# Gated cross-attention block with quantised projections and a SwiGLU feed-forward

A Trainium2 kernel in raw Bass, and a series of changes to it. Each change is traced through the code, then its result is given.

The kernel runs four batches: `body` is emitted for batch 0, for a `Fori` loop over batches 1 and 2, and for batch 3. TensorE makes the `A` products (scales, transposes, queries, keys, values), then the scores of 32 units in four head groups, then the `D` products of the output projection and feed-forward. ScalarE takes exponentials and high halves, VectorE takes row maxima, low halves and normalisations, and GpSimd splits the next context, rounds the feed-forward weights in 36 steps and computes inverse deviations. The sync queue stacks query and key halves into three slots of `qst` and `kst` and loads `xs` and `xres`. Semaphore counts order the queues against one another; the weight rounding is a two-slot exchange in which `w_magnitudes` on VectorE feeds GpSimd through `w_magnitude` and is released through `w_done` and `w_loaded`.

## The inputs

The reference program's inputs, by name, type and shape:

~~~text
x: float32 [4, 512, 512]
ctx_2048: float32 [4, 1024, 512]
g_xattn: float32 [1]
g_ffn: float32 [1]
L0_xattn_wq: float32 [512, 512]
L0_xattn_bq: float32 [512]
L0_xattn_wkv: float32 [1024, 512]
L0_xattn_bkv: float32 [1024]
L0_xattn_wp: float32 [512, 512]
L0_xattn_bp: float32 [512]
L0_ffn_gate_w: float32 [512, 1536]
L0_ffn_up_w: float32 [512, 1536]
L0_ffn_down_w: float32 [1536, 512]
L0_ffn_gate_scale: float32 [1536]
L0_ffn_up_scale: float32 [1536]
L0_ffn_down_scale: float32 [512]
~~~

## The kernel

This version passes the check below. Parts that the changes do not touch are left out, as marked.

~~~python
from contextlib import ExitStack
import numpy as np
import concourse.bass as bass
from concourse import mybir
ALU = mybir.AluOpType
ACT = mybir.ActivationFunctionType
AX = mybir.AxisListType
F32 = mybir.dt.float32
F16 = mybir.dt.float16
BF16 = mybir.dt.bfloat16
U16 = mybir.dt.uint16
P = 128
B, N, C = 4, 512, 512
M = 1024
H, DH = 16, 32
F = 1536
HG = P // DH
G = H // HG
CT, NT, MT, FT = C // P, N // P, M // P, F // P
SCALE = 1.0 / float(np.sqrt(DH))
EPS = 1e-5
ROUND = 1.5 * 2.0 ** 23
CMAX = 60000.0
A_RING = (5, 6, 7, 0, 1, 2)
A_SEQ = ["SX"] + [f"XT{c}" for c in range(CT)] + [f"Q{c}" for c in range(CT)] + [f"K{n}" for n in range(8)]
A_SEQ0 = A_SEQ[9:] + A_SEQ[:9] + [f"V{m}" for m in range(MT)]
HI_SEQ = [n for n in A_SEQ if n[0] in "QK"]
HI_SEQ0 = [n for n in A_SEQ0 if n[0] in "QK"]
D_SEQ_LAST = (["DEN"] + [f"O{t}" for t in range(NT)] + [f"OQT{c}" for c in range(CT)]
              + [f"PROJ{t}" for t in range(NT)] + [f"X2T{c}" for c in range(CT)]
              + [f"GU{i}" for i in range(2 * FT)] + [f"DOWN{t}" for t in range(NT)])
D_SEQ = (["V0"] + D_SEQ_LAST[0:5] + ["V1", "V2", "V3"] + D_SEQ_LAST[5:9] + ["V4"] + D_SEQ_LAST[9:13]
         + ["V5", "V6", "V7"] + D_SEQ_LAST[13:])
PIECES0 = {"V5": 4, "V6": 6, "V7": 6}
PIECES = {"K5": 4, "K6": 4, "K7": 5}
S_RING = (0, 1, 2)
M_RING = (3, 4)
M_GROUP = HG * NT * 2 + 1
M_USES = G * M_GROUP
O_BANKS, DEN_BANK = (5, 6), 7
UNITS = G * MT
MAX_PLAN = (6, 6, 5, 5, 5, 5, 0, 0)
SHIFT_UNIT = 6
P_SLOTS = 8
SLOTS = (0, 1, 2, 0)
CTX_CHUNK = 256
CHUNKS = M // CTX_CHUNK
WCH = 512
W_STEPS = 3 * (C * F // P // WCH)
STACK_DMAS = 6 * HG
DVE_WQ = 26
DVE_SETUP = 55
DVE_STEPS = 48
def a_base(b, first):
    return 0 if first else b * len(A_SEQ) + MT
def a_count(b, first, name):
    return a_base(b, first) + (A_SEQ0 if first else A_SEQ).index(name) + 1
def a_bank(first, name):
    return A_RING[(A_SEQ0 if first else A_SEQ).index(name) % len(A_RING)]
def hi_count(b, first, name):
    return b * len(HI_SEQ) + (HI_SEQ0 if first else HI_SEQ).index(name) + 1
def by_dve(name):
    return name[:2] not in ("OQ", "GU")
D_FREES = sum(map(by_dve, D_SEQ))
def d_full_count(b, last, name):
    return b * len(D_SEQ) + (D_SEQ_LAST if last else D_SEQ).index(name) + 1
def d_free_count(b, last, name):
    seq = D_SEQ_LAST if last else D_SEQ
    return b * D_FREES + sum(map(by_dve, seq[:seq.index(name) + 1]))
def d_bank(last, name):
    return (D_SEQ_LAST if last else D_SEQ).index(name) % 8
def pieces_of(first, name):
    plan, seq = (PIECES0, A_SEQ0) if first else (PIECES, A_SEQ)
    done = 0
    for n in seq:
        if n == name:
            return range(done, done + plan.get(n, 0))
        done += plan.get(n, 0)
    return range(done, M_GROUP - 1)
def unit_pieces(t):
    return range(sum(MAX_PLAN[:t]), sum(MAX_PLAN[:t + 1]))
class Steps:
    def __init__(self, eng, sem, per):
        self.eng, self.sem, self.per, self.n, self.b = eng, sem, per, 0, 0
    def batch(self, b):
        assert self.n in (0, self.per), self.n
        self.b, self.n = b, 0
    def mark(self, ins):
        ins.then_inc(self.sem, 1)
        self.n += 1
        return self.n
    def wait(self, n):
        self.eng.wait_ge(self.sem, self.b * self.per + n)
def build(nc, ctxT, x, wq, wkvT, wp, gate_w, up_w, down_w, bqT, bkT, bv, bp, gsT, usT, ds,
          g_x, g_f, out):
    with ExitStack() as ctx:
        def sb(name, shape, dt=F32):
            return ctx.enter_context(nc.sbuf_tensor(name, shape, dt))
        def sem(name):
            return ctx.enter_context(nc.semaphore(name))
        ps = ctx.enter_context(nc.psum_tensor("ps", [P, 8, 512], F32))
# ... lines 102 to 194 left out
        d_full, d_free, x2_hi, silu_done, fu_ready, f_hi, f_ready = (
            sem("d_full"), sem("d_free"), sem("x2_hi"), sem("silu_done"), sem("fu_ready"),
            sem("f_hi"), sem("f_ready"))
        def bank(n, rows=P, dt=F32):
            v = ps[0:rows, n, :]
            return v if dt == F32 else v.bitcast(dt)
        w_steps = []
        for src, dst in ((gate_w, w_gate), (up_w, w_up)):
            s = src.rearrange("(c p) f -> p c f", p=P)
            for c in range(CT):
                for k in range(F // WCH):
                    w_steps.append((s[:, c, k * WCH:(k + 1) * WCH], dst[:, c, k * WCH:(k + 1) * WCH]))
        s = down_w.rearrange("(c p) f -> p c f", p=P)
        for c in range(FT):
            w_steps.append((s[:, c, :], w_down[:, c, :]))
        assert len(w_steps) == W_STEPS
        block = ctx.enter_context(nc.Block())
        def batches(eng, body):
            body(0, True, False)
            with eng.Fori(1, B - 1) as b:
                body(b, False, False)
            body(B - 1, False, True)
        @block.sync
        def _(sp):
            wkv_rows = wkvT.rearrange("(c p) o -> p c o", p=P)
            sp.dma_start(wkst[:, :, 0:C], wkv_rows[:, :, 0:C]).then_inc(wk_in, 16)
            sp.dma_start(cst[:, :, :], ctxT[0].rearrange("(c p) m -> p c m", p=P)).then_inc(c0_in, 16)
            sp.dma_start(xs, x[0].rearrange("(t p) c -> p t c", p=P)).then_inc(xs_in, 16)
            sp.dma_start(wst, wq.rearrange("(t p) c -> p t c", p=P)).then_inc(wq_in, 16)
            sp.dma_start(wkst[:, :, C:2 * C], wkv_rows[:, :, C:2 * C]).then_inc(wv_in, 16)
            for dst, src in ((bk_c[:, :], bkT), (bq_c[:, :], bqT), (gs_c[:, :], gsT), (us_c[:, :], usT),
                             (bv_bc[:, :], bv.partition_broadcast(P)), (bp_bc[:, :], bp.partition_broadcast(P)),
                             (ds_bc[:, :], ds.partition_broadcast(P)),
                             (g_c[:, 0:1], g_x.partition_broadcast(P)), (g_c[:, 1:2], g_f.partition_broadcast(P))):
                sp.dma_start(dst, src).then_inc(consts_in, 16)
            sp.wait_ge(dve_setup, DVE_WQ)
            sp.dma_start(wst, wp.rearrange("(t p) c -> p t c", p=P)).then_inc(wp_in, 16)
            def body(b, first, last):
                def stack(dst_of, pairs, g):
                    for dst4, src in enumerate(pairs):
                        for j in range(HG):
                            sp.dma_start(dst_of[dst4 * DH:(dst4 + 1) * DH, SLOTS[g], j, :],
                                         src[j * DH:(j + 1) * DH, g, :]).then_inc(stack_in[SLOTS[g]], 16)
                for g in range(G):
                    if g == G - 1:
                        sp.wait_ge(s_full, (b * G + 1) * MT * HG)
                    else:
                        sp.wait_ge(a_free, a_count(b, first, f"Q{g}"))
                    stack(qst, (qhi, qlo, qhi), g)
                    if g < G - 1 and not first:
                        sp.wait_ge(a_free, a_count(b, first, f"K{2 * g + 1}"))
                    stack(kst, (khi, khi, klo), g)
                    if g == 0:
                        if not first:
                            sp.wait_ge(stored, b * 16)
                        sp.dma_start(xres[:, :, :], x[b].rearrange("(t p) c -> p t c", p=P)).then_inc(x_in, 16)
                if not last:
                    sp.wait_ge(s_full, (b + 1) * UNITS * HG)
                    sp.dma_start(xs, x[1:][b].rearrange("(t p) c -> p t c", p=P)).then_inc(xs_in, 16)
                sp.wait_ge(x_done, b * NT + NT)
                sp.dma_start(out[b].rearrange("(t p) c -> p t c", p=P), xres[:, :, :]).then_inc(stored, 16)
            batches(sp, body)
            sp.wait_ge(stored, B * 16)
        @block.gpsimd
        def _(pool):
            nc.gpsimd.memset(identf[:, :], 0.0).then_inc(pool_setup, 1)
            nc.gpsimd.memset(esel[:, :, :], 0.0).then_inc(pool_setup, 1)
            nc.gpsimd.memset(zero[:, :], 0.0).then_inc(pool_setup, 1)
            pool.wait_ge(pool_setup, 1)
            nc.gpsimd.affine_select(out=identf[:, :], in_=identf[:, :], compare_op=ALU.not_equal, fill=1.0,
                                    base=0, pattern=[[-1, P]], channel_multiplier=1).then_inc(pool_setup, 1)
            nc.gpsimd.memset(onesf[:, :], 1.0).then_inc(pool_setup, 1)
            nc.gpsimd.memset(mhalf[:, :], -0.5).then_inc(pool_setup, 1)
            pool.wait_ge(pool_setup, 4)
            nc.gpsimd.tensor_copy(identb[:, :], identf[:, :]).then_inc(pool_setup, 1)
            def load_ctx(b, c):
                pool.dma_start(cf[:, :, :], ctxT[b].rearrange("(c p) m -> p c m", p=P)[
                    :, :, c * CTX_CHUNK:(c + 1) * CTX_CHUNK]).then_inc(ctx_in, 16)
            def split_ctx(b, c):
                n = (b - 1) * CHUNKS + c + 1
                pool.wait_ge(ctx_in, n * 16)
                cols = slice(c * CTX_CHUNK, (c + 1) * CTX_CHUNK)
                nc.gpsimd.tensor_tensor(ctx_hi[:, :, cols], cf[:, :, :],
                                        zero[:, 0:1].unsqueeze(2).broadcast_to([P, CT, CTX_CHUNK]),
                                        ALU.add).then_inc(ctx_hi_done, 1)
                pool.wait_ge(ctx_hi_done, n)
                nc.gpsimd.tensor_tensor(ctx_lo[:, :, cols], cf[:, :, :], ctx_hi[:, :, cols],
                                        ALU.subtract).then_inc(ctx_ready, 1)
                pool.wait_ge(ctx_ready, n)
            def inverse_deviation(n):
                pool.wait_ge(var_ready, n)
                nc.gpsimd.tensor_tensor(rstd[:, :], mv[:, :, 1], mhalf[:, :], ALU.pow).then_inc(rstd_ready, 1)
            def w_load(k):
                pool.dma_start(w_in[:, k % 2, :], w_steps[k][0]).then_inc(w_loaded[k % 2], 16)
            pool.wait_ge(pool_setup, 7)
            inverse_deviation(1)
            pool.wait_ge(rstd_ready, 1)
            nc.gpsimd.memset(kst[96:97, :, :, :], 1.0).then_inc(rows_set, 1)
            pool.wait_ge(rows_set, 1)
            for g in range(G):
                nc.gpsimd.memset(esel[:, g, g:g + 1], 1.0).then_inc(rows_set, 1)
            pool.wait_ge(pe_setup, 3)
            pool.wait_ge(dve_setup, DVE_SETUP)
            def body(b, first, last):
                if first:
                    w_load(0)
                    w_load(1)
                    pool.wait_ge(act_setup, 2)
                pool.wait_ge(x_in, (b + 1) * 16)
                for t in range(NT):
                    nc.gpsimd.tensor_tensor(xres[:, t, :], xres[:, t, :], bp_bc[:, :], ALU.add).then_inc(x_biased, 1)
                if first:
                    for k in range(W_STEPS):
                        pool.wait_ge(w_magnitude, k + 1)
                        nc.gpsimd.tensor_tensor(w_in[:, k % 2, :], w_in[:, k % 2, :], w_mag[:, k % 2, :],
                                                ALU.add).then_inc(w_step, 1)
                        pool.wait_ge(w_step, k + 1)
                        nc.gpsimd.tensor_tensor(w_steps[k][1], w_in[:, k % 2, :], w_mag[:, k % 2, :],
                                                ALU.subtract).then_inc(w_done, 1)
                        if k + 2 < W_STEPS:
                            pool.wait_ge(w_done, k + 1)
                            w_load(k + 2)
                if not last:
                    pool.wait_ge(a_full, a_base(b, first) + len(A_SEQ0 if first else A_SEQ))
                    for c in range(CHUNKS):
                        load_ctx(b + 1, c)
                        split_ctx(b + 1, c)
                inverse_deviation(b * 2 + 2)
                for i in range(FT):
                    pool.wait_ge(f_hi, b * FT + i + 1)
                    nc.gpsimd.tensor_tensor(f2[:, 1, i, :], fus[:, i % 2, :], f2[:, 0, i, :],
                                            ALU.subtract).then_inc(f_ready, 1)
                    if i == 1 and not last:
                        inverse_deviation(b * 2 + 3)
            batches(pool, body)
        @block.scalar
        def _(act):
            act.wait_ge(wk_in, 16)
            for c in range(CT):
                nc.scalar.copy(wkv_hi[:, c, 0:C], wkst[:, c, 0:C]).then_inc(split_hi, 1)
            act.wait_ge(c0_in, 16)
            for c in range(CT):
                nc.scalar.copy(ctx_hi[:, c, :], cst[:, c, :]).then_inc(split_hi, 1)
            act.wait_ge(wv_in, 16)
            for c in range(CT):
                nc.scalar.copy(wkv_hi[:, c, C:2 * C], wkst[:, c, C:2 * C]).then_inc(split_hi, 1)
            act.wait_ge(consts_in, 9 * 16)
            nc.scalar.activation(tg_c[:, :], g_c[:, :], ACT.Tanh).then_inc(act_setup, 1)
            act.wait_ge(act_setup, 1)
            nc.scalar.activation(bp_bc[:, :], bp_bc[:, :], ACT.Copy, scale=tg_c[:, 0:1]).then_inc(act_setup, 1)
            nc.scalar.activation(ds_bc[:, :], ds_bc[:, :], ACT.Copy, scale=tg_c[:, 1:2]).then_inc(act_setup, 1)
            def halves(b, first, names):
                for name in names:
                    if name[0] == "Q":
                        ct = int(name[1:])
                        act.wait_ge(qt_ready, b * CT + ct + 1)
                        nc.scalar.activation(qhi[:, ct, :], qt[:, ct % 2, :], ACT.Identity,
                                             bias=bq_c[:, ct:ct + 1]).then_inc(a_hi, 1)
                    else:
                        ct, half = divmod(int(name[1:]), 2)
                        act.wait_ge(a_full, a_count(b, first, name))
                        nc.scalar.activation(khi[:, ct, half * 512:(half + 1) * 512], bank(a_bank(first, name)),
                                             ACT.Identity, bias=bk_c[:, ct:ct + 1]).then_inc(a_hi, 1)
            halves(0, True, HI_SEQ0[:8])
            def send_shifts(b, g):
                act.wait_ge(crow_ready, b * G + g + 1)
                act.dma_start(qst[96:97, SLOTS[g], :, :], crow[0:HG, g % 2, :]).then_inc(shift_in, 16)
            def body(b, first, last):
                halves(b, first, HI_SEQ0[8:] if first else HI_SEQ)
                if first:
                    act.wait_ge(pe_setup, 3)
                    nc.scalar.activation(swp_bc[:, :], bank(4), ACT.Copy, scale=tg_c[:, 0:1]).then_inc(act_setup, 1)
                send_shifts(b, 0)
                for u in range(UNITS):
                    g, t = divmod(u, MT)
                    if u >= 2:
                        act.wait_ge(p_used, b * UNITS + u - 1)
                    for j in range(HG):
                        i = u * HG + j
                        act.wait_ge(s_full, b * UNITS * HG + i + 1)
                        nc.scalar.activation(prob[:, i % P_SLOTS, :], bank(S_RING[i % 3]), ACT.Exp,
                                             scale=SCALE).then_inc(exp_done, 1)
                    if t == 1 and g > 0:
                        act.wait_ge(o_full, b * G + g)
                        nc.scalar.copy(oT[:, g - 1, :], bank(O_BANKS[(g - 1) % 2])).then_inc(o_out, 1)
                    if t == SHIFT_UNIT and g + 1 < G:
                        send_shifts(b, g + 1)
                act.wait_ge(p_used, (b + 1) * UNITS)
                nc.scalar.copy(denT, bank(DEN_BANK)).then_inc(den_out, 1)
                nc.scalar.copy(oT[:, G - 1, :], bank(O_BANKS[(G - 1) % 2])).then_inc(o_out, 1)
                for t in range(NT):
                    act.wait_ge(oy_ready, b * NT + t + 1)
                    nc.scalar.activation(oq[:, t, :], onrm[:, t, :], ACT.Copy, bias=-ROUND).then_inc(oq_ready, 1)
                for c in range(CT):
                    act.wait_ge(d_full, d_full_count(b, last, f"OQT{c}"))
                    nc.scalar.copy(xqT[:, c, :], bank(d_bank(last, f"OQT{c}"), dt=BF16)[:, 0:N]).then_inc(oqt_copied, 1)
                for c in range(CT):
                    act.wait_ge(d_full, d_full_count(b, last, f"X2T{c}"))
                    nc.scalar.copy(x2T[:, 0, c, :], bank(d_bank(last, f"X2T{c}"))).then_inc(x2_hi, 1)
                def f_split(i):
                    act.wait_ge(fu_ready, b * FT + i + 1)
                    nc.scalar.copy(f2[:, 0, i, :], fus[:, i % 2, :]).then_inc(f_hi, 1)
                for i in range(FT):
                    name = f"GU{2 * i}"
                    act.wait_ge(d_full, d_full_count(b, last, name))
                    if i >= 2:
                        act.wait_ge(fu_ready, b * FT + i - 1)
                    nc.scalar.activation(tmp[:, i % 2, :], bank(d_bank(last, name)), ACT.Silu,
                                         scale=gs_c[:, i:i + 1]).then_inc(silu_done, 1)
                    if i >= 1:
                        f_split(i - 1)
                f_split(FT - 1)
            batches(act, body)
        @block.vector
        def _(dve):
            step = Steps(dve, dve_step, DVE_STEPS)
            setup = [0]
            def chain(ins, wait=True):
                ins.then_inc(dve_setup, 1)
                setup[0] += 1
                if wait:
                    dve.wait_ge(dve_setup, setup[0])
            def quantise_weight(dst_scale):
                tiles = range(CT)
                for t in tiles:
                    chain(nc.vector.tensor_reduce(small[:, t:t + 1], wst[:, t, :], AX.X, ALU.max,
                                                  apply_absolute_value=True), t == CT - 1)
                chain(nc.vector.tensor_scalar(dst_scale[:, :], small[:, 0:CT], 1.0 / 127.0, 1e-8, ALU.mult, ALU.max))
                chain(nc.vector.reciprocal(small[:, CT:2 * CT], dst_scale[:, :]))
                for t in tiles:
                    w = wst[:, t, :]
                    chain(nc.vector.tensor_scalar(w, w, small[:, CT + t:CT + t + 1], 127.0, ALU.mult, ALU.min))
                    chain(nc.vector.tensor_scalar(w, w, -127.0, ROUND, ALU.max, ALU.add))
                    chain(nc.vector.tensor_scalar(wrows[:, t, :], w, -ROUND, None, ALU.add), t == CT - 1)
            def scales(step, src):
                for t in range(NT):
                    n = step.mark(nc.vector.tensor_reduce(am[:, t:t + 1], src[:, t, :], AX.X, ALU.max,
                                                          apply_absolute_value=True))
                step.wait(n)
                n = step.mark(nc.vector.tensor_scalar(sx[:, :], am[:, :], 1.0 / 127.0, 1e-8, ALU.mult, ALU.max))
                step.wait(n)
                step.wait(step.mark(nc.vector.reciprocal(rs[:, :], sx[:, :])))
            def rounded(step, src):
                n = [step.mark(nc.vector.tensor_scalar(src[:, t, :], src[:, t, :], rs[:, t:t + 1], 127.0,
                                                       ALU.mult, ALU.min)) for t in range(NT)]
                for t in range(NT):
                    step.wait(n[t])
                    yield t, nc.vector.tensor_scalar(src[:, t, :], src[:, t, :], -127.0, ROUND, ALU.max, ALU.add)
            def statistics(step, src, after=None):
                for t in range(NT):
                    if after:
                        step.wait(after[t])
                    n = step.mark(nc.vector.bn_stats(st6[:, t, :], src[:, t, :]))
                step.wait(n)
                nc.vector.memset(small[:, 8:9], 0.0)
                for t in range(NT):
                    m = step.mark(nc.vector.bn_aggr(mv[:, t, :], st6[:, t, :]))
                step.wait(m)
                nc.vector.tensor_scalar(mv[:, :, 1], mv[:, :, 1], EPS, None, ALU.add).then_inc(var_ready, 1)
            def normalised(dst, src):
                return [nc.vector.tensor_scalar(dst[:, t, :], src[:, t, :], mv[:, t, 0:1], rstd[:, t:t + 1],
                                                ALU.subtract, ALU.mult) for t in range(NT)]
            def x_integers(step, b):
# ... lines 458 to 465 left out
                for t in range(NT):
                    step.wait(ends[t])
                    nc.vector.tensor_scalar(xq[:, t, :], xs[:, t, :], -ROUND, None, ALU.add).then_inc(xq_ready, 1)
                dve.wait_ge(xq_ready, b * NT + 1)
                for t in range(NT):
                    nc.vector.tensor_scalar(diag[:, t * P:(t + 1) * P], identf[:, :], sx[:, t:t + 1], None,
                                            ALU.mult).then_inc(diag_ready, 1)
            def k_low(b, first, n):
                ct, half = divmod(n, 2)
                cols = slice(half * 512, (half + 1) * 512)
                dve.wait_ge(a_hi, hi_count(b, first, f"K{n}"))
                nc.vector.scalar_tensor_tensor(out=klo[:, ct, cols], in0=bank(a_bank(first, f"K{n}")),
                                               scalar=bk_c[:, ct:ct + 1], in1=khi[:, ct, cols],
                                               op0=ALU.add, op1=ALU.subtract).then_inc(a_free, 1)
            dve.wait_ge(split_hi, CT)
            for c in range(CT):
# ... lines 482 to 485 left out
            pre = Steps(dve, pre_step, 0)
            dve.wait_ge(xs_in, 16)
            statistics(pre, xs)
            dve.wait_ge(wq_in, 16)
# ... lines 490 to 496 left out
            for n in range(8):
                k_low(0, True, n)
            dve.wait_ge(pe_setup, 1)
            chain(nc.vector.tensor_copy(wqT[:, :, :].rearrange("p (a c) n -> p a c n", a=2),
                                        ps[:, 3:5, :].bitcast(BF16).rearrange("p a (c n) -> p a c n", c=2)))
# ... lines 502 to 505 left out
            def projection_weights():
                dve.wait_ge(wp_in, 16)
                quantise_weight(sw_p)
                for t in range(CT):
                    chain(nc.vector.tensor_scalar(wdiag[:, t * P:(t + 1) * P], identf[:, :], sw_p[:, t:t + 1], None,
                                                  ALU.mult), False)
                dve.wait_ge(pe_setup, 2)
                chain(nc.vector.tensor_copy(wpT[:, 0:2, :], ps[:, 3, :].bitcast(BF16).rearrange("p (c n) -> p c n", c=2)))
                chain(nc.vector.tensor_copy(wpT[:, 2:4, :], w_bank2()))
                assert setup[0] == DVE_SETUP, setup[0]
            def w_bank2():
                return ps[:, 4, :].bitcast(BF16).rearrange("p (c n) -> p c n", c=2)
            w_next = [0]
            def w_magnitudes():
                k = w_next[0]
                if k == W_STEPS:
                    return
                w_next[0] += 1
                dve.wait_ge(w_loaded[k % 2], 16 * (k // 2 + 1))
                if k >= 2:
                    dve.wait_ge(w_done, k - 1)
                nc.vector.tensor_scalar(w_mag[:, k % 2, :].bitcast(U16),
                                        w_in[:, k % 2, :].bitcast(U16).rearrange("p (n h) -> p n h", h=2)[:, :, 1],
                                        0x7F80, None, ALU.bitwise_and).then_inc(w_mask, 1)
                dve.wait_ge(w_mask, k + 1)
                nc.vector.tensor_scalar(w_mag[:, k % 2, :], w_mag[:, k % 2, :], 2.0 ** -6, 1.5 * 2.0 ** 20,
                                        ALU.max, ALU.mult).then_inc(w_magnitude, 1)
            def piece_max(b, g, i):
                u = g * M_GROUP + i
                j, t, half = i // (NT * 2), i // 2 % NT, i % 2
                dve.wait_ge(m_full, b * M_USES + u + 1)
                nc.vector.tensor_reduce(mx[:, j, t, half:half + 1], bank(M_RING[u % 2]), AX.X,
                                        ALU.max).then_inc(m_free, 1)
            def shifts(b, g):
                u = g * M_GROUP + M_GROUP - 1
                dve.wait_ge(m_free, (b * G + g + 1) * (M_GROUP - 1))
                n = step.mark(nc.vector.tensor_tensor(
                    cm[:, :, :].rearrange("p t j -> p j t"), mx[:, :, :, 0], mx[:, :, :, 1], ALU.max))
                step.wait(n)
                nc.vector.tensor_scalar(cm[:, :, :], cm[:, :, :], CMAX, -CMAX, ALU.min,
                                        ALU.max).then_inc(cm_ready, 1)
                dve.wait_ge(m_full, b * M_USES + u + 1)
                nc.vector.tensor_scalar(crow[0:HG, g % 2, :], bank(M_RING[u % 2], HG), -1.0, None,
                                        ALU.mult).then_inc(crow_ready, 1)
            def body(b, first, last):
                step.batch(b)
                def v_tile(full, count, bank_no, free, mt):
                    dve.wait_ge(full, count)
                    nc.vector.tensor_tensor(vv[:, mt, :], bank(bank_no), bv_bc[:, :], ALU.add).then_inc(free, 1)
                def next_v(*tiles):
                    for mt in tiles:
                        if not last:
                            v_tile(d_full, d_full_count(b, last, f"V{mt}"), d_bank(last, f"V{mt}"), d_free, mt)
                for name in (A_SEQ0[8:] if first else A_SEQ):
                    n = int(name[-1]) if name != "SX" else 0
                    src = bank(a_bank(first, name))
                    if name == "SX":
                        dve.wait_ge(a_full, a_count(b, first, name))
                        nc.vector.tensor_copy(sx_bc, src).then_inc(a_free, 1)
                    elif name[:2] == "XT":
                        dve.wait_ge(a_full, a_count(b, first, name))
                        nc.vector.tensor_copy(xqT[:, n, :], bank(a_bank(first, name), dt=BF16)[:, 0:N]).then_inc(a_free, 1)
                    elif name[0] == "Q":
                        if n == 0:
                            dve.wait_ge(a_free, a_count(b, first, "SX"))
                        dve.wait_ge(a_full, a_count(b, first, name))
                        if n >= 2:
                            dve.wait_ge(a_free, a_count(b, first, f"Q{n - 2}"))
                        nc.vector.scalar_tensor_tensor(
                            out=qt[:, n % 2, :], in0=src, scalar=sw_q[:, n:n + 1], in1=sx_bc,
                            op0=ALU.mult, op1=ALU.mult).then_inc(qt_ready, 1)
                        dve.wait_ge(a_hi, hi_count(b, first, name))
                        nc.vector.scalar_tensor_tensor(out=qlo[:, n, :], in0=qt[:, n % 2, :], scalar=bq_c[:, n:n + 1],
                                                       in1=qhi[:, n, :], op0=ALU.add, op1=ALU.subtract).then_inc(a_free, 1)
                        if first and n == CT - 1:
                            projection_weights()
                    elif name[0] == "K":
                        k_low(b, first, n)
                    else:
                        v_tile(a_full, a_count(b, first, name), a_bank(first, name), a_free, n)
                    for i in pieces_of(first, name):
                        piece_max(b, 0, i)
                for i in pieces_of(first, None):
                    piece_max(b, 0, i)
                shifts(b, 0)
                for u in range(UNITS):
                    g, t = divmod(u, MT)
                    if g + 1 < G:
                        for i in unit_pieces(t):
                            piece_max(b, g + 1, i)
                        if t == SHIFT_UNIT:
                            shifts(b, g + 1)
                    if first:
                        w_magnitudes()
                if first:
                    for _ in range(W_STEPS - UNITS):
                        w_magnitudes()
                next_v(0)
                dve.wait_ge(d_full, d_full_count(b, last, "DEN"))
                for t in range(NT):
                    m = nc.vector.reciprocal(rden[:, t, :].rearrange("p (g j) -> p g j", g=G),
                                             bank(d_bank(last, "DEN"))[:, t * P:(t + 1) * P].rearrange(
                                                 "p (j r) -> p r j", j=HG)[:, 0:G, :])
                m.then_inc(d_free, 1)
                dve.wait_ge(d_free, d_free_count(b, last, "DEN"))
                for t in range(NT):
                    name = f"O{t}"
                    dve.wait_ge(d_full, d_full_count(b, last, name))
                    nc.vector.tensor_tensor(onrm[:, t, :].rearrange("p (h d) -> p h d", h=H),
                                            bank(d_bank(last, name)).rearrange("p (h d) -> p h d", h=H),
                                            rden[:, t, :].unsqueeze(2).broadcast_to([P, H, DH]),
                                            ALU.mult).then_inc(d_free, 1)
                dve.wait_ge(d_free, d_free_count(b, last, f"O{NT - 1}"))
                scales(step, onrm)
                for t, ins in rounded(step, onrm):
                    ins.then_inc(oy_ready, 1)
                next_v(1, 2, 3)
                dve.wait_ge(x_biased, b * NT + NT)
                next_v(4)
                x1_steps = []
# ... lines 626 to 642 left out
                for c in range(CT):
                    dve.wait_ge(x2_hi, b * CT + c + 1)
                    nc.vector.tensor_tensor(x2T[:, 1, c, :], bank(d_bank(last, f"X2T{c}")), x2T[:, 0, c, :],
                                            ALU.subtract).then_inc(d_free, 1)
                ahead = None
                for i in range(FT):
# ... lines 649 to 656 left out
                    if not last:
                        if i == 0:
                            dve.wait_ge(xs_in, (b + 2) * 16)
                            statistics(step, xs)
                        elif i == 3:
# ... lines 662 to 666 left out
                for t in range(NT):
# ... lines 668 to 673 left out
                    dve.wait_ge(d_free, d_free_count(b, last, name))
                    nc.vector.tensor_tensor(xres[:, t, :], xres[:, t, :], tmp[:, t % 2, :], ALU.add).then_inc(x_done, 1)
            batches(dve, body)
        @block.tensor
        def _(pe):
            def turn(out, blocks, last=None):
                for k, r in enumerate(blocks):
                    ident = identf if r.dtype == F32 else identb
                    mm = nc.tensor.transpose(out[:, k * P:(k + 1) * P], r, ident[:, :])
                if last is not None:
                    mm.then_inc(last, 1)
                return mm
            def turn_weights():
                for c in range(CT):
                    out = bank(3 + c // 2, dt=BF16)[:, (c % 2) * C:(c % 2 + 1) * C]
                    mm = turn(out, [wrows[:, t, c * P:(c + 1) * P] for t in range(CT)])
                mm.then_inc(pe_setup, 1)
            def pair(out, terms, last):
                for k, (l, r) in enumerate(terms):
                    mm = nc.tensor.matmul(out, l, r, start=(k == 0), stop=(k == len(terms) - 1))
                mm.then_inc(last, 1)
            def v_product(out, mt, last):
                m = slice(mt * P, (mt + 1) * P)
                pair(out, [t for k in range(CT) for t in (
                    (ctx_hi[:, k, m], wkv_hi[:, k, C:2 * C]), (ctx_lo[:, k, m], wkv_hi[:, k, C:2 * C]),
                    (ctx_hi[:, k, m], wkv_lo[:, k, C:2 * C]))], last)
            def m_wait(b, u):
                u -= 2
                if u < 0:
                    return
                g, i = divmod(u, M_GROUP)
                if i == M_GROUP - 1:
                    pe.wait_ge(crow_ready, b * G + g + 1)
                else:
                    pe.wait_ge(m_free, (b * G + g) * (M_GROUP - 1) + i + 1)
            def stack_count(b, g):
                return (b * 2 + g // 3 + 1 if SLOTS[g] == 0 else b + 1) * STACK_DMAS * 16
            def piece(b, g, i):
                u = g * M_GROUP + i
                j, t, half = i // (NT * 2), i // 2 % NT, i % 2
                if i == 0:
                    pe.wait_ge(stack_in[SLOTS[g]], stack_count(b, g))
                m_wait(b, u)
                nc.tensor.matmul(bank(M_RING[u % 2]), qst[0:96, SLOTS[g], j, t * P:(t + 1) * P],
                                 kst[0:96, SLOTS[g], j, half * 512:(half + 1) * 512], start=True, stop=True
                                 ).then_inc(m_full, 1)
            def turn_shifts(b, g):
                u = g * M_GROUP + M_GROUP - 1
                m_wait(b, u)
                pe.wait_ge(cm_ready, b * G + g + 1)
                for t in range(NT):
                    mm = nc.tensor.transpose(bank(M_RING[u % 2], HG)[:, t * P:(t + 1) * P], cm[:, t, :], identf[:, :])
                mm.then_inc(m_full, 1)
            def score(b, u, j):
                g, t = divmod(u, MT)
                if t == 0 and j == 0:
                    pe.wait_ge(shift_in, 16 * (b * G + g + 1))
                i = u * HG + j
                if i >= 3:
                    pe.wait_ge(exp_done, b * UNITS * HG + i - 2)
                nc.tensor.matmul(bank(S_RING[i % 3]), kst[0:97, SLOTS[g], j, t * P:(t + 1) * P],
                                 qst[0:97, SLOTS[g], j, :], start=True, stop=True).then_inc(s_full, 1)
            def values(b, u):
                g, t = divmod(u, MT)
                pe.wait_ge(exp_done, b * UNITS * HG + (u + 1) * HG)
                if t == 0 and g >= 2:
                    pe.wait_ge(o_out, b * G + g - 1)
# ... lines 741 to 747 left out
            def sums(b, u):
                g = u // MT
                for j in range(HG):
                    mm = nc.tensor.matmul(ps[j * DH:(j + 1) * DH, DEN_BANK, :], esel[:, g, :],
                                          prob[:, (u * HG + j) % P_SLOTS, :],
                                          start=(u == 0), stop=(u == UNITS - 1))
                mm.then_inc(p_used, 1)
            def k_product(b, first, n):
                ct, half = divmod(n, 2)
                o, m = slice(ct * P, (ct + 1) * P), slice(half * 512, (half + 1) * 512)
                pair(bank(a_bank(first, f"K{n}")), [t for k in range(CT) for t in (
                    (wkv_hi[:, k, o], ctx_hi[:, k, m]), (wkv_hi[:, k, o], ctx_lo[:, k, m]),
                    (wkv_lo[:, k, o], ctx_hi[:, k, m]))], a_full)
            def a_wait(b, first, name):
                seq = A_SEQ0 if first else A_SEQ
                n = seq.index(name) - len(A_RING)
                if n >= 0:
                    pe.wait_ge(a_free, a_count(b, first, seq[n]))
                elif not first and A_RING[n] in (1, 2):
                    pe.wait_ge(d_free, b * D_FREES - (3 if A_RING[n] == 1 else 2))
            pe.wait_ge(split_hi, 2 * CT)
            pe.wait_ge(dve_setup, 2 * CT)
            for n in range(8):
                a_wait(0, True, f"K{n}")
                k_product(0, True, n)
                if n == 5:
                    pe.wait_ge(pool_setup, 7)
                    pe.wait_ge(dve_setup, DVE_WQ)
                    turn_weights()
            def body(b, first, last):
                for name in (A_SEQ0[8:] if first else A_SEQ):
# ... lines 779 to 791 left out
                    elif name[0] == "Q":
                        if n == 0:
                            pe.wait_ge(a_free, a_count(b, first, f"XT{CT - 1}"))
                            if first:
                                pe.wait_ge(dve_setup, DVE_WQ + 1)
                        a_wait(b, first, name)
                        pair(out, [(wqT[:, k, n * P:(n + 1) * P], xqT[:, k, :]) for k in range(CT)], a_full)
                        if first and n == CT - 1:
                            pe.wait_ge(dve_setup, DVE_SETUP - 6)
                            turn_weights()
                            pe.wait_ge(dve_setup, DVE_SETUP)
                            for t in range(CT):
                                mm = nc.tensor.matmul(bank(4)[:, t * P:(t + 1) * P], onesf[:, :],
                                                      wdiag[:, t * P:(t + 1) * P], start=True, stop=True)
                            mm.then_inc(pe_setup, 1)
                    elif name[0] == "K":
                        if n == 0:
# ... lines 809 to 811 left out
                    else:
                        if n == 0:
                            pe.wait_ge(dve_setup, DVE_WQ + 1 + CT)
                        a_wait(b, first, name)
                        v_product(out, n, a_full)
# ... lines 817 to 826 left out
                if first:
                    pe.wait_ge(rows_set, 1 + G)
                pe.wait_ge(a_free, a_base(b, first) + len(A_SEQ0 if first else A_SEQ))
                for u in range(UNITS):
                    g, t = divmod(u, MT)
                    pieces = list(unit_pieces(t)) if g + 1 < G else []
                    def some(n):
                        for i in pieces[:n]:
                            piece(b, g + 1, i)
                        del pieces[:n]
# ... lines 837 to 866 left out
                for name in (D_SEQ_LAST if last else D_SEQ):
# ... lines 868 to 896 left out
                    elif name[:2] == "GU":
                        i, k = divmod(n, 2)
                        if first and i % (WCH // P) == 0:
                            pe.wait_ge(w_done, (k * CT + CT - 1) * (F // WCH) + i // (WCH // P) + 1)
                        pair(out, [((w_gate, w_up)[k][:, c, i * P:(i + 1) * P], x2T[:, s, c, :])
                                   for c in range(CT) for s in range(2)], d_full)
                    else:
                        for i in range(FT):
                            if n == 0:
                                if first:
                                    pe.wait_ge(w_done, 2 * CT * (F // WCH) + i + 1)
                                pe.wait_ge(f_ready, b * FT + i + 1)
                            for s in range(2):
# ... lines 910 to 913 left out
def kernel(**inputs):
# ... lines 915 to 939 left out
    for name, v in laid.items():
        v = np.ascontiguousarray(v)
        arrays[f"in_{name}"] = v
        args[name] = nc.dram_tensor(f"in_{name}", v.shape, mybir.dt.from_np(v.dtype), kind="ExternalInput").ap()
    out = nc.dram_tensor("out", (B, N, C), F32, kind="ExternalOutput").ap()
# ... lines 945 to 948 left out
~~~

## The check

Each version is built for the chip and then run in the instruction-level simulator with its race detector on. The run must end, and the outputs must be finite and agree with the reference within bounds. A version can fail by a data race (a PSUM bank conflict among them), a semaphore race, a deadlock, NaN or inf, wrong values, a read of memory that it has not written, or a refusal by the build. The simulator fills memory that was never written with NaN and refuses most reads of bytes that still belong to an earlier tile.

## Change 1, to the kernel above

~~~diff
--- before.py
+++ after.py
@@ -595,10 +595,9 @@
                             piece_max(b, g + 1, i)
                         if t == SHIFT_UNIT:
                             shifts(b, g + 1)
-                    if first:
+                    if first and g > 0:
                         w_magnitudes()
-                if first:
-                    for _ in range(W_STEPS - UNITS):
+                    if first and g == G - 1:
                         w_magnitudes()
                 next_v(0)
                 dve.wait_ge(d_full, d_full_count(b, last, "DEN"))
~~~

In the first batch the vector queue now calls `w_magnitudes` once per unit when `g > 0` and once more per unit in the last group, replacing the per-unit calls and trailing loop. Two things are to be checked: whether the waits on `w_loaded` and `w_done` can be met at the new call sites, and whether the calls add up to at least `W_STEPS`.

A call for step k ≥ 2 waits for `w_loaded[k % 2]` at `16 * (k // 2 + 1)` and for `w_done` at `k - 1`. GpSimd supplies both from steps up to k - 2, whose magnitudes the vector queue has already issued. The setup counts and `x_in` that GpSimd awaits before its loop need no call, so the new sites do not block.

Groups 1 and 2 make 8 calls each and group 3 makes 16, which is 32. `W_STEPS` is 3 × 12 = 36. `w_magnitude` ends at 32, and GpSimd at k = 32 stands at `pool.wait_ge(w_magnitude, k + 1)`, waiting for 33.

The vector queue goes on to `next_v(0)` and waits for `d_full` at 1, the `V0` product of batch 1. That product reads batch 1's `ctx_hi` and `ctx_lo`, which `split_ctx` writes on GpSimd only after the weight loop. GpSimd waits for a 33rd magnitude, the vector queue has no call left to issue and waits for a product that needs GpSimd. `oy_ready` and `x_done` lie further down the vector queue, so the scalar and sync queues stop as well.

Verdict: it deadlocks.

Result: the version deadlocked.

~~~text
DeadlockException: Deadlock detected!
simulate(): machine quiescent with 59 timeline(s) still parked — deadlock:
  core 0 I-10259: parked on DeviceAcquire { device: Engine { engine: Activation, component: ISSUE_QUEUE }, role: OTHER, parts: DeviceParts { mask: 65535, mode: 0 } }
  core 0 I-1257: parked on SemWait { wait: SyncWait { sync_type: semaphore, id: 137, ant_name: Some("oy_ready"), wait_mode: sem_ge_imm, wait_value: Some(1), wait_reg: None }, receive_overhead_ns: 8 }
  core 0 I-1259: parked on DeviceAcquire { device: Engine { engine: Activation, component: WAIT_STAGE }, role: OTHER, parts: DeviceParts { mask: 65535, mode: 0 } }
  core 0 I-1261: parked on DeviceAcquire { device: Engine { engine: Activation, component: WAIT_STAGE }, role: OTHER, parts: DeviceParts { mask: 65535, mode: 0 } }
[cut]
~~~

## Change 2, to the kernel above

This one passes the check and is taken as given; some later changes start from it.

~~~diff
--- before.py
+++ after.py
@@ -47,6 +47,7 @@
 CHUNKS = M // CTX_CHUNK
 WCH = 512
 W_STEPS = 3 * (C * F // P // WCH)
+W_EARLY = W_STEPS // 3
 STACK_DMAS = 6 * HG
 DVE_WQ = 26
 DVE_SETUP = 55
@@ -293,32 +294,35 @@
             pool.wait_ge(rows_set, 1)
             for g in range(G):
                 nc.gpsimd.memset(esel[:, g, g:g + 1], 1.0).then_inc(rows_set, 1)
-            pool.wait_ge(pe_setup, 3)
-            pool.wait_ge(dve_setup, DVE_SETUP)
+            def round_weights(steps):
+                for k in steps:
+                    pool.wait_ge(w_magnitude, k + 1)
+                    nc.gpsimd.tensor_tensor(w_in[:, k % 2, :], w_in[:, k % 2, :], w_mag[:, k % 2, :],
+                                            ALU.add).then_inc(w_step, 1)
+                    pool.wait_ge(w_step, k + 1)
+                    nc.gpsimd.tensor_tensor(w_steps[k][1], w_in[:, k % 2, :], w_mag[:, k % 2, :],
+                                            ALU.subtract).then_inc(w_done, 1)
+                    if k + 2 < W_STEPS:
+                        pool.wait_ge(w_done, k + 1)
+                        w_load(k + 2)
+            w_load(0)
+            w_load(1)
+            round_weights(range(W_EARLY))
             def body(b, first, last):
                 if first:
-                    w_load(0)
-                    w_load(1)
                     pool.wait_ge(act_setup, 2)
                 pool.wait_ge(x_in, (b + 1) * 16)
                 for t in range(NT):
                     nc.gpsimd.tensor_tensor(xres[:, t, :], xres[:, t, :], bp_bc[:, :], ALU.add).then_inc(x_biased, 1)
-                if first:
-                    for k in range(W_STEPS):
-                        pool.wait_ge(w_magnitude, k + 1)
-                        nc.gpsimd.tensor_tensor(w_in[:, k % 2, :], w_in[:, k % 2, :], w_mag[:, k % 2, :],
-                                                ALU.add).then_inc(w_step, 1)
-                        pool.wait_ge(w_step, k + 1)
-                        nc.gpsimd.tensor_tensor(w_steps[k][1], w_in[:, k % 2, :], w_mag[:, k % 2, :],
-                                                ALU.subtract).then_inc(w_done, 1)
-                        if k + 2 < W_STEPS:
-                            pool.wait_ge(w_done, k + 1)
-                            w_load(k + 2)
                 if not last:
                     pool.wait_ge(a_full, a_base(b, first) + len(A_SEQ0 if first else A_SEQ))
                     for c in range(CHUNKS):
                         load_ctx(b + 1, c)
                         split_ctx(b + 1, c)
+                if first:
+                    pool.wait_ge(pe_setup, 3)
+                    pool.wait_ge(dve_setup, DVE_SETUP)
+                    round_weights(range(W_EARLY, W_STEPS))
                 inverse_deviation(b * 2 + 2)
                 for i in range(FT):
                     pool.wait_ge(f_hi, b * FT + i + 1)
@@ -583,10 +587,13 @@
                         k_low(b, first, n)
                     else:
                         v_tile(a_full, a_count(b, first, name), a_bank(first, name), a_free, n)
+                        w_magnitudes()
                     for i in pieces_of(first, name):
                         piece_max(b, 0, i)
                 for i in pieces_of(first, None):
                     piece_max(b, 0, i)
+                    if first and i % 4 == 3 and w_next[0] < W_EARLY:
+                        w_magnitudes()
                 shifts(b, 0)
                 for u in range(UNITS):
                     g, t = divmod(u, MT)
@@ -595,10 +602,7 @@
                             piece_max(b, g + 1, i)
                         if t == SHIFT_UNIT:
                             shifts(b, g + 1)
-                    if first:
-                        w_magnitudes()
-                if first:
-                    for _ in range(W_STEPS - UNITS):
+                    if first and u >= MT:
                         w_magnitudes()
                 next_v(0)
                 dve.wait_ge(d_full, d_full_count(b, last, "DEN"))
~~~

## Change 3, on top of change 2

~~~diff
--- before.py
+++ after.py
@@ -587,13 +587,12 @@
                         k_low(b, first, n)
                     else:
                         v_tile(a_full, a_count(b, first, name), a_bank(first, name), a_free, n)
-                        w_magnitudes()
+                        if n in (0, 1, 3, 5):
+                            w_magnitudes()
                     for i in pieces_of(first, name):
                         piece_max(b, 0, i)
                 for i in pieces_of(first, None):
                     piece_max(b, 0, i)
-                    if first and i % 4 == 3 and w_next[0] < W_EARLY:
-                        w_magnitudes()
                 shifts(b, 0)
                 for u in range(UNITS):
                     g, t = divmod(u, MT)
@@ -602,7 +601,9 @@
                             piece_max(b, g + 1, i)
                         if t == SHIFT_UNIT:
                             shifts(b, g + 1)
-                    if first and u >= MT:
+                    if first and g > 0:
+                        w_magnitudes()
+                    if first and g == G - 1:
                         w_magnitudes()
                 next_v(0)
                 dve.wait_ge(d_full, d_full_count(b, last, "DEN"))
~~~

The vector queue now calls `w_magnitudes` after four of the `V` tiles, once per unit when `g > 0`, and once more per unit in the last group; the calls among the pieces are removed. Two things are to be checked: whether the calls reach `W_STEPS`, and whether nothing the vector queue needs before group 1 ends depends on GpSimd having finished `round_weights(range(W_EARLY))`.

Of the two `A` sequences `A_SEQ0` alone holds `V` names, so the tiles 0, 1, 3 and 5 give 4 calls, all in the first batch. Groups 1 and 2 give 8 calls each and group 3 gives 16. The sum is 4 + 16 + 16 = 36, which equals `W_STEPS`, and GpSimd receives every magnitude it waits for.

Four magnitudes exist before the units, so GpSimd stands at k = 4 until u = 8 supplies the fifth; u = 15 supplies the twelfth. Behind those steps lie `x_biased`, the context split and `inverse_deviation(b * 2 + 2)`. The vector queue asks for `x_biased` and the next `V0` only after the units. In groups 0 and 1 `piece_max` and `shifts` wait on tensor products, whose stacks come from the sync queue, and `rows_set` reaches 5 before `w_load(0)`.

Steps 12 and 13 use loads issued at GpSimd steps 10 and 11. Step 14, at u = 18, needs the load issued at step 12, behind the split. The split waits for `a_full` at 25, which the `V7` product completed before the units, so the circle stays open.

Verdict: it passes the check.

Result: the version passed the check.

## Change 4, on top of change 2

~~~diff
--- before.py
+++ after.py
@@ -587,13 +587,10 @@
                         k_low(b, first, n)
                     else:
                         v_tile(a_full, a_count(b, first, name), a_bank(first, name), a_free, n)
-                        w_magnitudes()
                     for i in pieces_of(first, name):
                         piece_max(b, 0, i)
                 for i in pieces_of(first, None):
                     piece_max(b, 0, i)
-                    if first and i % 4 == 3 and w_next[0] < W_EARLY:
-                        w_magnitudes()
                 shifts(b, 0)
                 for u in range(UNITS):
                     g, t = divmod(u, MT)
@@ -602,7 +599,10 @@
                             piece_max(b, g + 1, i)
                         if t == SHIFT_UNIT:
                             shifts(b, g + 1)
-                    if first and u >= MT:
+                    if first:
+                        w_magnitudes()
+                if first:
+                    for _ in range(W_STEPS - UNITS):
                         w_magnitudes()
                 next_v(0)
                 dve.wait_ge(d_full, d_full_count(b, last, "DEN"))
~~~

The `w_magnitudes` calls after the `V` tiles and among the pieces are removed, and the first batch makes one call per unit plus `W_STEPS - UNITS` calls afterwards. Two things are to be checked: whether no wait reached before the units depends on GpSimd finishing its first `W_EARLY` steps, and whether the calls reach `W_STEPS` with each wait on `w_done` satisfiable.

GpSimd issues `w_load(0)` and `w_load(1)` and stands at `w_magnitude` 1 until unit 0. Before its units the tensor queue waits for `rows_set` at 1 + G = 5; the `kst` memset and four `esel` memsets raise it ahead of `w_load(0)`. The vector queue's tiles and pieces wait on `a_full`, `a_hi` and `m_full`, raised by the tensor and scalar queues, and the stacks come from the sync queue. Of the work behind the 12 early steps, `x_biased` and the split context are asked for only after the units.

The units make 32 calls and the trailing loop `W_STEPS - UNITS` = 4, together 36, so step k falls on unit k up to 31. Step k ≥ 2 waits for `w_done` at `k - 1`, meaning steps through k - 2, and their magnitudes were issued by earlier calls.

Step 14 is the first to need a load issued behind the split, at GpSimd's step 12. By then u = 0 to 11 have released the early steps, and the split and step 12 stand behind `a_full` at 25, `x_in`, `act_setup`, `pe_setup` and `dve_setup`, none of which needs a later call.

Verdict: it passes the check.

Result: the version passed the check.

## Change 5, on top of change 4

~~~diff
--- before.py
+++ after.py
@@ -587,10 +587,14 @@
                         k_low(b, first, n)
                     else:
                         v_tile(a_full, a_count(b, first, name), a_bank(first, name), a_free, n)
+                        if n in (0, 1, 3, 5):
+                            w_magnitudes()
                     for i in pieces_of(first, name):
                         piece_max(b, 0, i)
                 for i in pieces_of(first, None):
                     piece_max(b, 0, i)
+                    if first and i % 4 == 3 and w_next[0] < W_EARLY:
+                        w_magnitudes()
                 shifts(b, 0)
                 for u in range(UNITS):
                     g, t = divmod(u, MT)
~~~

Calls to `w_magnitudes` are added after four of the `V` tiles and, while `w_next[0] < W_EARLY`, after every fourth piece of `pieces_of(first, None)`, with the per-unit and trailing calls kept. Two things are to be checked: whether calls made after `w_next[0]` reaches `W_STEPS` emit nothing, and whether the waits on `w_loaded` and `w_done` can be met at the added sites.

`w_next[0]` is a Python counter, and `if k == W_STEPS:` returns before the counter moves or any instruction is emitted. The `V` tiles make 4 calls. `PIECES0` places 16 pieces, so `pieces_of(first, None)` is 16 to 31, and 19, 23, 27 and 31 make 4 more while the counter runs from 4 to 7, below 12. The units then issue steps 8 to 35 at u = 0 to 27. The last four units and the four trailing calls return empty, and exactly 36 magnitudes are issued.

At the `V0` call step 0 needs the first load, which GpSimd issues after `inverse_deviation(1)` and the `rows_set` memsets; `var_ready` 1 comes from the statistics taken before the batches. Each step k ≥ 2 needs `w_done` at `k - 1`, and GpSimd reaches that with magnitudes already issued.

Step 14 falls at u = 6 and needs the load that GpSimd issues at step 12, behind the context split. The split and step 12 stand behind `a_full` at 25, finished when `V7` was read, and behind `x_in`, `act_setup`, `pe_setup` and `dve_setup`. None of these waits on the vector queue's next call.

Verdict: it passes the check.

Result: the version passed the check.

## Change 6, on top of change 2

~~~diff
--- before.py
+++ after.py
@@ -587,7 +587,8 @@
                         k_low(b, first, n)
                     else:
                         v_tile(a_full, a_count(b, first, name), a_bank(first, name), a_free, n)
-                        w_magnitudes()
+                        if n in (0, 1, 3, 5):
+                            w_magnitudes()
                     for i in pieces_of(first, name):
                         piece_max(b, 0, i)
                 for i in pieces_of(first, None):
~~~

The call to `w_magnitudes` after each `V` tile is now made only for tiles 0, 1, 3 and 5. Two things are to be checked: whether the calls across the `V` tiles, the pieces and the units add up to at least `W_STEPS`, and whether GpSimd can finish the `W_EARLY` steps of `round_weights` before anything the vector queue waits on requires it.

The tiles 0, 1, 3 and 5 make 4 calls. `pieces_of(first, None)` is 16 to 31, and the guard `i % 4 == 3` admits 19, 23, 27 and 31, with the counter at 4 to 7, below `W_EARLY`: 4 more. `u >= MT` admits u = 8 to 31, 24 calls. The sum is 32, and `W_STEPS` is 36.

The early steps do finish. GpSimd stands at k = 8 until u = 8, and u = 11 supplies the twelfth magnitude. The waits of group 0 are met by the tensor, sync, scalar and vector queues, and `rows_set` is raised before `w_load(0)`, so nothing there needs the early steps. It then adds `bp_bc`, splits the next context and enters `round_weights(range(W_EARLY, W_STEPS))`.

At k = 32 it waits for `w_magnitude` at 33, while the counter stopped at 32. `inverse_deviation(b * 2 + 2)`, which raises `rstd_ready` to 2, stands behind that loop. The vector queue passes the projection and needs this second `rstd` for the feed-forward normalisation. It stops there with no call left, GpSimd waits for it, the scalar queue waits for the `X2T0` product, and `x_done` never reaches the sync queue.

Verdict: it deadlocks.

Result: the version deadlocked.

~~~text
DeadlockException: Deadlock detected!
simulate(): machine quiescent with 24 timeline(s) still parked — deadlock:
  core 0 I-10259: parked on DeviceAcquire { device: Engine { engine: Activation, component: WAIT_STAGE }, role: OTHER, parts: DeviceParts { mask: 65535, mode: 0 } }
  core 0 I-1273: parked on SemWait { wait: SyncWait { sync_type: semaphore, id: 155, ant_name: Some("d_full"), wait_mode: sem_ge_imm, wait_value: Some(22), wait_reg: None }, receive_overhead_ns: 8 }
  core 0 I-1275: parked on DeviceAcquire { device: Engine { engine: Activation, component: WAIT_STAGE }, role: OTHER, parts: DeviceParts { mask: 65535, mode: 0 } }
  core 0 I-1277: parked on DeviceAcquire { device: Engine { engine: Activation, component: WAIT_STAGE }, role: OTHER, parts: DeviceParts { mask: 65535, mode: 0 } }
[cut]
~~~

## Change 7, on top of change 2

~~~diff
--- before.py
+++ after.py
@@ -587,7 +587,6 @@
                         k_low(b, first, n)
                     else:
                         v_tile(a_full, a_count(b, first, name), a_bank(first, name), a_free, n)
-                        w_magnitudes()
                     for i in pieces_of(first, name):
                         piece_max(b, 0, i)
                 for i in pieces_of(first, None):
@@ -602,7 +601,9 @@
                             piece_max(b, g + 1, i)
                         if t == SHIFT_UNIT:
                             shifts(b, g + 1)
-                    if first and u >= MT:
+                    if first and g > 0:
+                        w_magnitudes()
+                    if first and g == G - 1:
                         w_magnitudes()
                 next_v(0)
                 dve.wait_ge(d_full, d_full_count(b, last, "DEN"))
~~~

The `w_magnitudes` calls after the `V` tiles are removed, and the units now make one call when `g > 0` and one more in the last group. Two things are to be checked: whether the waits of GpSimd on `w_magnitude` for the first `W_EARLY` steps hold up nothing that group 1 needs, and whether the remaining calls add up to at least `W_STEPS`.

With no call at the `V` tiles, the pieces 19, 23, 27 and 31 of `pieces_of(first, None)` issue steps 0 to 3. GpSimd then stands at k = 4 until u = 8, and u = 8 to 15 issue steps 4 to 11, so it leaves the early steps as group 1 ends. Group 1's scores wait on `shift_in` and `exp_done`, its pieces on `stack_in`, `m_free` and `crow_ready`; the sync, scalar and vector queues raise these. `rows_set` reaches 5 ahead of `w_load(0)`. `x_biased` and the split context, which lie behind the early steps, are wanted only after the units.

The calls are 4 from the pieces, 24 from `g > 0` and 8 more from `g == G - 1`: 36, equal to `W_STEPS`. GpSimd's last wait on `w_magnitude`, at 36, is met.

Each step k ≥ 2 waits for `w_done` at `k - 1`, reachable with magnitudes already issued. Step 14, at u = 18, also needs the load GpSimd issues at step 12 behind the context split. That split waits for `a_full` at 25, complete since the `V7` product, so no circle forms.

Verdict: it passes the check.

Result: the version passed the check.
